# A change to a kernel

A Trainium2 kernel in raw Bass. Each change is traced through the code before it is run; then its result is given, and at the end why.

## The inputs

From the reference program:

~~~python
kernel_name = 'mk_gnn_resnorm_d1_gnn_r32_c59dbb'
_drawn_inputs = setup_inputs
def setup_inputs(seed: int=0):
    np.random.seed(seed)
    _w = jnp.asarray
    def _rec_inputs():
        import jax
        import jax.numpy as jnp
        _gk = jax.random.key(seed)
        x = -0.0003713 + 1 * jax.random.normal(jax.random.fold_in(_gk, 1), (3125, 256), jnp.float32)
        src = jax.random.randint(jax.random.fold_in(_gk, 2), (50000,), 0, 3125, jnp.int32)
        dst = jax.random.randint(jax.random.fold_in(_gk, 3), (50000,), 0, 3125, jnp.int32)
        _o = jnp.argsort(dst, stable=True)
        src = src[_o]
        dst = dst[_o]
        edge_type_8 = jax.random.randint(jax.random.fold_in(_gk, 12), (50000,), 0, 8, jnp.int32)
        return (x, src, dst, edge_type_8)
    x, src, dst, edge_type_8 = _rec_inputs()
    def _L0_gnn_setup():
        import jax, jax.numpy as jnp
        import numpy as np
        N, E = (50000, 25000)
        IN = HID = OUT = 256
        K = 3
        def _gcn_norm(edge_index, num_nodes):
            row, col = (edge_index[0], edge_index[1])
            deg = jax.ops.segment_sum(jnp.ones((edge_index.shape[1],), jnp.float32), col, num_segments=num_nodes)
            dis = jnp.where(deg > 0, jax.lax.rsqrt(jnp.maximum(deg, 1.0)), 0.0)
            return dis[row] * dis[col]
        def _tagconv(x, src, dst, norm, W, b):
            out = x @ W[0]
            h = x
            for k in range(1, K + 1):
                msg = norm[:, None] * h[src]
                h = jax.ops.segment_sum(msg, dst, num_segments=x.shape[0])
                out = out + h @ W[k]
            return out + b
        key = jax.random.key(seed)
        ks = jax.random.split(key, 9)
        s = 0.02
        return {'x': jax.random.normal(ks[0], (N, IN), dtype=jnp.float32), 'edge_index': jax.random.randint(ks[1], (2, E), 0, N, dtype=jnp.int32), 'edge_type': jax.random.randint(ks[2], (E,), 0, 8, dtype=jnp.int32), 'W1': jax.random.normal(ks[3], (K + 1, IN, HID), dtype=jnp.float32) * s, 'b1': jnp.zeros((HID,), dtype=jnp.float32), 'W2': jax.random.normal(ks[4], (K + 1, HID, HID), dtype=jnp.float32) * s, 'b2': jnp.zeros((HID,), dtype=jnp.float32), 'W3': jax.random.normal(ks[5], (K + 1, HID, OUT), dtype=jnp.float32) * s, 'b3': jnp.zeros((OUT,), dtype=jnp.float32)}
    _L0_gnn_all = _L0_gnn_setup()
    _L0_gnn_in = {k: v for k, v in _L0_gnn_all.items() if k in ('W1', 'b1', 'W2', 'b2', 'W3', 'b3')}
    del _L0_gnn_all
    return {'x': x, 'src': src, 'dst': dst, 'edge_type_8': edge_type_8, 'L0_gnn_W1': _L0_gnn_in['W1'], 'L0_gnn_b1': _L0_gnn_in['b1'], 'L0_gnn_W2': _L0_gnn_in['W2'], 'L0_gnn_b2': _L0_gnn_in['b2'], 'L0_gnn_W3': _L0_gnn_in['W3'], 'L0_gnn_b3': _L0_gnn_in['b3']}
def setup_inputs(seed=0):
    import zlib
    import numpy as np
    out = dict(_drawn_inputs(seed))
    spreads = {'L0_gnn_b1': (0.0, 0.544), 'L0_gnn_b2': (0.0, 0.1), 'L0_gnn_b3': (0.0, 0.1)}
    factors = {'L0_gnn_W1': 3.608}
    for name, (base, spread) in spreads.items():
        noise = np.random.default_rng([zlib.crc32(name.encode()), seed]).standard_normal(out[name].shape)
        drawn = base * np.exp(spread * noise) if base else spread * noise
        out[name] = jnp.asarray(drawn.astype(out[name].dtype))
    for name, factor in factors.items():
        out[name] = (out[name] * factor).astype(out[name].dtype)
    return out
~~~

## The kernel

This version passes the check below. Parts that the changes do not touch are left out, as marked.

~~~python
from contextlib import ExitStack
import concourse.bass as bass
from concourse import mybir
P = 128
N = 3125
E = 50000
F = 256
NT = 25
NP = NT * P
TAIL = N - (NT - 1) * P
EVEN = TAIL // 16 * 16
WIN = 128
GRAN = 16
GD = 5
GS = 4
GW = GS * GD
TD = 19
ND = TD * P
DENSE = [*range(TD), NT - 1]
TAILAT = (NT - 1) * P
BH = GS * -(-ND // GW)
BT = TAILAT // GD
NTB = -(-N // GD) - BT
NW = BH + NTB
NG = -(-NW // GS)
NC = BH * GD
TC = TAILAT - BT * GD
NQ = 3
QW = 5
QK = -(-BH // P)
HALF = 64
GH = 32
GV = 5
PG = 2
PW = PG * GV
PF = PW - 1
NPAIR = -(-(N - ND) // (PG * GH))
NE = NPAIR * PW
NR = NE + NTB
# ... lines 40 to 42 left out
WG = WIN // GRAN
FULL = (GV - 1) * WG
# ... lines 45 to 49 left out
HP = 125
HN = N // HP
HV = HN + 1
KQ = 2
QB = 2 * QW + 1
MID = (GD - 1) / 2
VALID = MID * MID + 0.5
KEYS = NT * GD
BV = 8
NB = -(-NW // BV)
NO = 3
CST = 22
SPREAD = 17
RULED = 24
# ... lines 64 to 70 left out
AQ = (0, 1)
VL = 2
RB = 4
SC = 64.0
SV = 16.0
# ... lines 76 to 93 left out
def schedule():
# ... lines 95 to 99 left out
    for L in range(3):
        for k in (2, 1, 0):
            done, at, turned, fresh = [], 0, 0, []
            steps = FIRST if (L, k) == (0, 2) else LAST if (L, k) == (2, 0) else STEPS
            for i, t in enumerate(DENSE):
# ... lines 105 to 117 left out
                at = steps.get(i, at)
# ... lines 119 to 140 left out
    slots, use, before = list(range(NFIRST)), {}, {}
# ... lines 142 to 149 left out
        before[b] = n
    return out
def general_path(nc, x, edges, Ws, bb, vd, out, A8, bank, cst, dg, w, g, lnb, identf, onesf, S, s_msg):
    line = []
    region = A8[:, :, :].rearrange("p a b -> p (a b)")
    at = [0]
# ... lines 156 to 198 left out
    def deg_pe(e, i, n0):
        e.wait_ge(S["s_lp"], i + n0 + 1)
        e.matmul(DG[:, 0:NT], oh[:, 0:P], oh[:, P:P + NT], start=False, stop=False,
                 skip_group_check=True).then_inc(S["s_ld"], 1)
# ... lines 203 to 234 left out
    for L in range(3):
# ... lines 236 to 242 left out
        for k in (2, 1, 0):
            for q in range(NQ):
# ... lines 245 to 262 left out
                def hop_pe(e, i, n0, ms=s_msg[loops[0] - 1], tiles=tiles, accs=accs):
                    e.wait_ge(S["s_lp"], 2 * i + n0 + n0 - NCH + 2)
                    e.wait_ge(ms, i * 16 + 16)
                    for n, t in enumerate(tiles):
                        mm = e.matmul(accs[t], oh[:, n * P:(n + 1) * P], msg, start=False, stop=False,
                                      skip_group_check=True)
# ... lines 269 to 367 left out
def bass_tag_gnn_layernorm(nc, x, table, heads, edges, Ws, bs, vd, vh, out):
# ... lines 369 to 391 left out
                free_of[(L, k, st)] = ("s_ps", pe_no[(L, k, tile_of(st))] + 1)
    order = {(L, k): sorted(range(NT), key=lambda t: pe_no[(L, k, t)]) for L in range(3) for k in range(4)}
    vbuf = {(L, k): (L + 3 - k) % 2 for L in range(3) for k in (3, 2, 1)}
    with ExitStack() as ctx:
# ... lines 396 to 402 left out
        AT = sb("AT", [P, NT, TC + HALF], F16)
        V = [sb(f"V{i}", [P, NT, 512], F16) for i in range(2)]
        SG = sb("SG", [P, NE, GH], F8)
        KS = sb("KS", [P, NR], I32)
        KD = sb("KD", [P, NR], F16)
        found = sb("found", [4 * NPAIR, 1], F32)
        less = sb("less", [4 * NPAIR, 1], F32)
        per = sb("per", [NR, 8], F32)
        mid = sb("mid", [NR, 2], F32)
        tk = sb("tk", [P, 5, NTB], F32)
        GB = sb("GB", [P, NSLOT, 512], F16)
# ... lines 414 to 416 left out
        identf = sb("identf", [P, P], F32)
# ... lines 418 to 427 left out
        dg = sb("dg", [P, 8, NT], F32)
        cst = sb("cst", [P, 5, NT], F32)
# ... lines 430 to 437 left out
        onesf = sb("onesf", [P, 2], F32)
# ... lines 439 to 445 left out
        OB = w1[:, 0:NO * P * BV].rearrange("p (r u j v) -> p r u j v", r=NO, u=BV // VL, v=VL)
# ... lines 447 to 450 left out
        v0 = V[0][:, :, :].rearrange("p a b -> p (a b)")
        g1 = gT[:, :, :, :, :].rearrange("p a b c d -> p (a b c d)")
        gb = GB[:, :, :].rearrange("p a b -> p (a b)")
        U2 = HV // VL
        OH = v0[0:HP, 6400:6400 + HV * HALF].rearrange("p (u j v) -> p u j v", u=U2, v=VL)
        OQ = v0[0:HP, 8192:8192 + HV * QB].rearrange("p (u j v) -> p u j v", u=U2, v=VL)
# ... lines 457 to 463 stand in the diff
        m_low, m_from, m_past = (gb[0:HALF, 512 + 2 * P * i:512 + 2 * P * (i + 1)].bitcast(F32) for i in range(3))
        G = g1[:, 8960:8960 + 4 * P * (QW + 1)].bitcast(I32).rearrange("p (q s e) -> p q s e", q=QW + 1, s=2)
        wf, tf = (z[:, :, :].rearrange("p a b -> p (a b)") for z in (w, t1))
        gf = v0[:, 10240:10240 + 2 * P * QW].bitcast(F32)
        hI, hm, hp, hq = (tf[0:HP, 32 * i:32 * i + HV].bitcast(I32) for i in range(4))
        hpf, hqf, hs = (tf[0:HP, 128 + 16 * i:128 + 16 * i + HV // 2].bitcast(F16) for i in range(3))
        upto = tf[0:HALF, 192:192 + QB]
        bank = [ps(f"pb{i}", [P, 512], F32) for i in range(8)]
# ... lines 472 to 482 left out
            if before:
                user[e] = before[-1]
        last_init = max(e for e in range(NT) if bank_of[e] > 4)
        PB = [bank[bank_of[e]] for e in range(len(p_of))]
        TB = bank[3:5]
# ... lines 488 to 494 stand in the diff
        t2 = w[:, 2:4, :]
        s_xl = [sem(f"s_xl{i}") for i in range(RB)]
        s_x = [sem(f"s_x{i}") for i in range(len(XC) - 1)]
        s_ol = [sem(f"s_ol{i}") for i in range(RB)]
        s_msg = [sem(f"s_msg{i}") for i in range(9 * NQ)]
# ... lines 500 to 503 left out
        general = general_path(nc, x, edges, Ws, bb, vd, out, A8, bank, cst, dg, w, g, lnb, identf, onesf, S, s_msg)
# ... lines 505 to 512 left out
        def _(sp):
            def landed():
                for i in range(RB):
                    sp.wait_ge(s_ol[i], 16 * (len(range(i, NT, RB)) + (i == (NT - 1) % RB)))
            def store(n):
                t = order[(2, 0)][n]
                sp.wait_ge(S["s_o"], n + 1)
                if t == NT - 1:
                    sp.dma_start(out[t * P:t * P + EVEN, :], g[0:EVEN, n % RB, :]).then_inc(s_ol[n % RB], 16)
                    sp.dma_start(out[t * P + EVEN:N, :], g[EVEN:TAIL, n % RB, :]).then_inc(s_ol[n % RB], 16)
                    return
                sp.dma_start(out[t * P:t * P + rows(t), :], g[0:rows(t), n % RB, :]).then_inc(s_ol[n % RB], 16)
            def keep(L, k, n):
                t = order[(L, k)][n]
                b = vbuf[(L, k)]
                sp.wait_ge(S["s_v"], v_no[(L, k, t)] + 1)
                if t < NT - 1:
                    sp.dma_start(vh[b][t * P:t * P + P, :], V[b][:, t, :]).then_inc(s_vd[b], 16)
                    return
                sp.dma_start(vh[b][t * P:t * P + HALF, 0:F], V[b][0:HALF, t, 0:F]).then_inc(s_vd[b], 16)
                sp.dma_start(vh[b][t * P:t * P + HALF, F:512], V[b][HALF:P, t, 0:F]).then_inc(s_vd[b], 16)
            def fetch_w(m):
                i = m
                L, c, k = 1 + m // 8, m // 4 % 2, m % 4
                if m >= RB:
                    sp.wait_ge(S["s_wq"], m - RB + 1)
                sp.dma_start(xr[:, i % RB, :], Ws[L][k, c * P:(c + 1) * P, :]).then_inc(s_xl[i % RB], 16)
            def fetch_x(n):
                i = 16 + n
                t = order[(2, 0)][n]
                sp.wait_ge(*((S["s_wq"], 16 + n - RB + 1) if n < RB else (S["s_z"], n - RB + 1)))
                sp.dma_start(xr[0:rows(t), i % RB, :], x[t * P:t * P + rows(t), :]).then_inc(s_xl[i % RB], 16)
            sp.dma_start(hI[:, 0:HN], heads.rearrange("(p i) -> p i", i=HN)).then_inc(S["s_h"], 16)
            for c in range(2):
                sp.dma_start(Wraw[:, 4 * c:4 * c + 4, :], Ws[0][:, c * P:(c + 1) * P, :].rearrange("k f n -> f k n"))\
                  .then_inc(S["s_w"], 16)
            def fetch_first(c):
                a, b = XC[c], XC[c + 1]
                if b == NT:
                    sp.dma_start(XT[a][0:TAIL, :], x[a * P:N, :]).then_inc(s_x[c], 16)
                    return
                at = 256 * a + 4096 if a < 9 else 256 * (a - 9)
                sp.dma_start(v1.bitcast(F32)[:, at:at + F * (b - a)].rearrange("p (t n) -> p t n", n=F),
                             x[a * P:b * P, :].rearrange("(t p) n -> p t n", p=P)).then_inc(s_x[c], 16)
            for c in range(3):
# ... lines 558 to 563 stand in the diff
                fetch_first(c)
            for n in range(NT):
                keep(0, 3, n)
            for m in range(RB):
                fetch_w(m)
            for L, k in HOPS[:-1]:
# ... lines 570 to 583 left out
            ending(sp, "sp", landed)
        @block.gpsimd
        def _(pool):
            iota = dict(channel_multiplier=0, allow_small_or_imprecise_dtypes=True)
            pool.memset(ones16[:, :], 1.0).then_inc(S["s_cst"], 1)
            pool.iota(iotaB, pattern=[[1, P], [0, VL]], base=0, **iota).then_inc(S["s_cst"], 1)
            pool.iota(iotaQ, pattern=[[1, QB], [0, VL]], base=0, **iota).then_inc(S["s_cst"], 1)
            pool.memset(gb[0:HALF, 512:512 + 6 * P].bitcast(F32), 1.0).then_inc(S["s_cst"], 1)
            pool.wait_ge(S["s_cst"], 4)
            pool.affine_select(out=m_low, in_=m_low, compare_op=ALU.is_gt, fill=0.0, base=0,
                               pattern=[[1, P]], channel_multiplier=-1).then_inc(S["s_cst"], 1)
            pool.affine_select(out=m_from, in_=m_from, compare_op=ALU.is_ge, fill=0.0, base=0,
                               pattern=[[-1, P]], channel_multiplier=1).then_inc(S["s_cst"], 1)
            pool.affine_select(out=m_past, in_=m_past, compare_op=ALU.is_gt, fill=0.0, base=-HALF,
                               pattern=[[1, P]], channel_multiplier=-1).then_inc(S["s_cst"], 1)
            pool.wait_ge(S["s_cst"], 5)
            pool.affine_select(out=m_low, in_=m_low, compare_op=ALU.is_ge, fill=0.0, base=HALF,
                               pattern=[[-1, P]], channel_multiplier=1).then_inc(S["s_cst"], 1)
            for j, (step, first) in enumerate(((PG * GH, ND), (PG * GH, ND + PG * GH), (PG * GH, ND + GH),
                                               (GD, BT * GD))):
                pool.iota(iotaG[:, NPAIR * j:NPAIR * (j + 1), :], pattern=[[step, NPAIR], [0, VL]], base=first - JZ,
                          **iota).then_inc(S["s_cst"], 1)
            pool.iota(thr[:, 0, :], pattern=[[GD * P, QW]], base=0, channel_multiplier=GD,
                      allow_small_or_imprecise_dtypes=True).then_inc(S["s_cst"], 1)
            pool.memset(identf[:, :], 0.0).then_inc(S["s_cst"], 1)
            pool.wait_ge(S["s_cst"], 14)
            pool.tensor_scalar(thr[:, 1, :], thr[:, 0, :], MID, 0.0, ALU.add, ALU.add).then_inc(S["s_cst"], 1)
            pool.affine_select(out=identf[:, :], in_=identf[:, :], compare_op=ALU.not_equal, fill=1.0, base=0,
                               pattern=[[-1, P]], channel_multiplier=1).then_inc(S["s_cst"], 1)
            pool.iota(thS[:, :], pattern=[[-2, GD + 1]], base=GD, **iota).then_inc(S["s_cst"], 1)
            pool.memset(places, 0.0).then_inc(S["s_pl5"], 1)
            pool.wait_ge(S["s_pl5"], 1)
            pool.affine_select(out=places, in_=places, compare_op=ALU.not_equal, fill=1.0, base=GD - 1,
                               pattern=[[-1, GD * P + GD - 1]], channel_multiplier=GD).then_inc(S["s_pl5"], 1)
# ... lines 618 to 621 left out
            pool.memset(less[:, :], -1.0).then_inc(S["s_pc"], 1)
            pool.wait_ge(S["s_pc"], 1)
            pool.affine_select(out=less[:, :], in_=less[:, :], compare_op=ALU.is_ge, fill=-float(FULL), base=NPAIR - 1,
                               pattern=[[0, 1]], channel_multiplier=-1).then_inc(S["s_pc"], 1)
            pool.wait_ge(S["s_pc"], 2)
            pool.affine_select(out=less[:, :], in_=less[:, :], compare_op=ALU.is_ge, fill=-1.0, base=2 * NPAIR - 1,
                               pattern=[[0, 1]], channel_multiplier=-1).then_inc(S["s_pc"], 1)
            pool.memset(mine, 0.0).then_inc(S["s_pc"], 1)
            pool.memset(rules, 0.0).then_inc(S["s_pc"], 1)
            pool.memset(onesf[:, :], 1.0).then_inc(S["s_cst"], 1)
# ... lines 632 to 642 stand in the diff
            def picked(z, j, n, width, value=1.0):
                pool.affine_select(out=z, in_=z, compare_op=ALU.not_equal, fill=value, base=-NPAIR * j,
                                   pattern=[[-1, n], [0, width]], channel_multiplier=1).then_inc(S["s_pc"], 1)
            picked(to[:, 0], 0, NPAIR, PW)
            picked(to[:, 1], 2, NPAIR, PW)
            picked(to[:, 2, :, 0:GV - 1], 0, NPAIR, GV - 1)
            picked(to[:, 2, :, GV + 1:PW], 1, NPAIR, GV - 1)
            picked(mine[:, 2, NE:NR].unsqueeze(2), 3, NTB, 1)
            picked(to[:, 3, :, GV - 1:GV], 0, NPAIR, 1, -float(GRAN))
            picked(to[:, 3, :, GV:GV + 1], 1, NPAIR, 1, float(GRAN))
            pool.iota(place, pattern=[[1, P]], base=0, **iota).then_inc(S["s_pc"], 1)
            for n, many in enumerate((float(E), 0.0, 15.0, float(E))):
                pool.memset(want[:, n:n + 1], many).then_inc(S["s_cst"], 1)
            steps5 = 0
            def done5(ins):
                nonlocal steps5
# ... lines 659 to 664 stand in the diff
                done5(pool.tensor_scalar(idx[0:NR, QW:QW + 1], mid[:, 0:1], per[:, 0:1], per[:, 6:7], ALU.mult,
                                         ALU.add))
                pool.indirect_dma_start(G[0:NR, QW, :, :].rearrange("p s e -> p (s e)"), None, table[:, :],
                                        bass.IndirectOffsetOnAxis(ap=idx[0:NR, QW:QW + 1], axis=0))\
                    .then_inc(s_gl[QW], 16)
            def place_edges():
                pool.wait_ge(S["s_pc"], RULED + 1)
                done5(pool.tensor_scalar(mid[:, 1:2], mid[:, 0:1], per[:, 1:2], per[:, 7:8], ALU.mult, ALU.add))
                done5(pool.tensor_scalar(place, place, per[:, 2:3], mid[:, 1:2], ALU.mult, ALU.add))
                done5(pool.tensor_scalar(place, place, -1.0, 0.0, ALU.max, ALU.min))
                done5(pool.tensor_scalar(place, place, OUTSIDE, per[:, 3:4], ALU.mult, ALU.subtract))
            def pass_edges():
                pool.wait_ge(S["s_ki"], QK // KQ)
                pool.wait_ge(s_gl[QW], 16)
                pool.tensor_copy(wf[0:NR, 0:P], G[0:NR, QW, 0, :]).then_inc(S["s_k5"], 1)
                done5(pool.tensor_copy(wf[0:NR, P:2 * P], G[0:NR, QW, 1, :]))
                pool.tensor_tensor(wf[0:NR, P:2 * P], wf[0:NR, P:2 * P], place, ALU.add).then_inc(S["s_k5"], 1)
            pool.wait_ge(S["s_cs"], 1)
            for t in range(NT):
                if t in XC:
                    pool.wait_ge(s_x[XC.index(t)], 16)
                if t >= RB:
# ... lines 687 to 692 stand in the diff
            for h, (L, k) in enumerate(HOPS):
                pool.wait_ge(s_vd[vbuf[(L, k + 1)]], 16 * (NT + 1) * (h // 2 + 1))
                was = None
                for st in range(NST):
                    for d, p in fetches(st):
                        slot, _, before = RING[NGA * h + d]
                        if before is not None:
                            hop, earlier = divmod(before, NGA)
                            key = (*HOPS[hop], step_of[earlier])
                            if key != was:
                                name, count = free_of[key]
                                pool.wait_ge(S[name], count)
                            was = key
# ... lines 706 to 710 left out
        def _(act):
            act.wait_ge(S["s_cst"], 1)
# ... lines 713 to 715 left out
            for c in range(2):
                act.activation(hl[:, 4 * c:4 * c + 4, 0:F], Wraw[:, 4 * c:4 * c + 4, :], ACT.Copy,
                               scale=SV).then_inc(S["s_whi"], 1)
                act.wait_ge(S["s_whi"], c + 1)
                act.activation(Wsc[:, 4 * c:4 * c + 4, :], hl[:, 4 * c:4 * c + 4, 0:F], ACT.Copy,
                               scale=SC).then_inc(S["s_wp"], 1)
            act.wait_ge(S["s_cst"], 17)
# ... lines 723 to 728 left out
            act.wait_ge(S["s_gc"], 1)
            act.wait_ge(S["s_pc"], 3)
            act.activation(found[:, :], bank[1][0:4 * NPAIR, 0:1], ACT.Relu, bias=less[:, :]).then_inc(S["s_cp5"], 1)
            act.wait_ge(S["s_cst"], 18)
            act.activation(lnb[:, 1, 0:2], onesf[:, :], ACT.Sqrt)
            act.wait_ge(S["s_dg"], 1)
            act.activation(dg[:, 2, :], dg[:, 1, :], ACT.Sqrt).then_inc(S["s_sq"], 1)
# ... lines 736 to 741 stand in the diff
                z, at = (A8, gi * GW) if gi * GW < NC else (AT, gi * GW - NC)
                to = z[:, :, at:at + n * GD]
                act.activation(to.rearrange("p a (g w) -> p a g w", w=GD),
                               BB[gi % 2][:, 0:n * KEYS].rearrange("p (g a w) -> p a g w", a=NT, w=GD),
                               ACT.Copy, saturate=False).then_inc(S["s_ev"], 1)
            def last_rows(i):
                act.wait_ge(S["s_ev"], groups_of(i)[-1] + 1)
                if i == TD:
                    act.wait_ge(S["s_at0"], 1)
                    act.activation(AT[HALF:P, NT - 1, :], AT[0:HALF, NT - 1, :], ACT.Copy,
                                   scale=1.0 / SC).then_inc(S["s_at"], 1)
                    return
                act.activation(A8[HALF:P, NT - 1, i * P:(i + 1) * P], A8[0:HALF, NT - 1, i * P:(i + 1) * P], ACT.Copy,
                               scale=1.0 / SC, saturate=False).then_inc(S["s_at"], 1)
# ... lines 756 to 761 left out
            was = None
            for it in trailing(SCHED, 0, 2):
                for gi in EARLY.get(was, ()):
                    columns(gi)
                    if gi == groups_of(0)[-1]:
                        last_rows(0)
# ... lines 768 to 776 stand in the diff
                    continue
                if it[0] == "A":
                    if it[1] + 1 < len(DENSE):
                        last_rows(it[1] + 1)
                    continue
                if it[0] == "T":
# ... lines 783 to 785 left out
                    act.activation(gT[:, t, :, 0, :], TB[j % 2][:, 0:F].rearrange("p (c m) -> p c m", c=2),
                                   ACT.Copy, scale=1.0 / SC).then_inc(S["s_th"], 1)
# ... lines 788 to 790 left out
                if what == "V":
                    v = v_no[(L, k, t)]
                    act.wait_ge(S["s_d1"], e + 1)
                    r = P if t < NT - 1 else HALF
                    act.activation(V[vbuf[(L, k)]][0:r, t, 0:F], PB[e][0:r, 0:F], ACT.Copy,
                                   scale=1.0 / SC).then_inc(S["s_a2"], 1)
                    n = n_of[(L, k, t)]
                    if k == 1 and L < 2 and n < 8:
# ... lines 799 to 804 left out
                        act.activation(high, xr[:, i % RB, :], ACT.Copy, scale=SV).then_inc(S["s_wi"], 1)
                        act.wait_ge(S["s_wi"], 2 * m + 1)
                        if m >= 2:
                            act.wait_ge(S["s_wq"], m - 1)
                        act.activation(w[:, 2 + n % 2, :], high, ACT.Copy, scale=SC).then_inc(S["s_wi"], 1)
                    continue
                act.wait_ge(S["s_ps"], e + 1)
                if e >= RB:
                    act.wait_ge(S["s_d1"], e - RB + 1)
# ... lines 814 to 820 left out
                act.activation(t1[0:r, e % RB, :], lo, ACT.Copy, scale=sc).then_inc(S["s_a1"], 1)
# ... lines 822 to 835 left out
        def _(pe):
            def emptied(was):
                if was[1] > 0:
                    pe.wait_ge(S["s_v"], v_no[was] + 1)
                else:
                    pe.wait_ge(S["s_d1"], pe_no[was] + 1)
            def build(gi):
# ... lines 843 to 846 left out
                for k in range(min(GS, NW - gi * GS)):
                    vis = GS * gi + k
                    b = vis // BV
                    if k == 0 or vis % BV == 0:
                        pe.wait_ge(S["s_ob"], 2 * b + 2)
                    mm = pe.matmul(BB[gi % 2][:, k * KEYS:(k + 1) * KEYS], OB[:, b % NO, vis % BV // VL, :, vis % VL],
                                   OK[:, b % NO, vis % BV // VL, :, vis % VL], start=(k == 0), stop=True, skip_group_check=True)
                mm.then_inc(S["s_vis"], 1)
            pe.wait_ge(S["s_cst"], 1)
            for i in range(HN):
                pe.wait_ge(S["s_oh"], 2 + (i >= 2 * (U2 // 2)))
                mm = pe.matmul(bank[0][0:HALF, 0:QB], OH[:, i // VL, :, i % VL], OQ[:, i // VL, :, i % VL],
                               start=(i == 0), stop=(i == HN - 1), skip_group_check=True)
            mm.then_inc(S["s_cnt"], 1)
            pe.wait_ge(S["s_cst"], 8)
            pe.wait_ge(S["s_up"], 1)
            for n, (m, a) in enumerate(((m_low, 1), (m_from, 0), (m_past, 2))):
                mm = pe.matmul(bank[7][:, 0:QW], m, upto[:, a:a + 2 * QW - 1:2], start=(n == 0), stop=(n == 2),
                               skip_group_check=True)
            mm.then_inc(S["s_cnt"], 1)
            pe.wait_ge(S["s_og"], 1)
            for i in range(HN):
                mm = pe.matmul(bank[1][0:4 * NPAIR, 0:1], OG[:, i // VL, :, i % VL], ones16[0:HP, 0:1], start=(i == 0),
                               stop=(i == HN - 1), skip_group_check=True)
            mm.then_inc(S["s_gc"], 1)
            pe.wait_ge(S["s_pl5"], 2)
            pe.wait_ge(S["s_dw"], 3)
            for b in range(GD):
                for i in range(GD):
                    at = P * b - i + GD - 1
# ... lines 877 to 882 stand in the diff
                pe.wait_ge(S["s_kb"], c)
                pe.wait_ge(S["s_ka"], c)
                for m in range(2):
                    for q in range(KQ):
                        at = 2 * KQ * P * c + KQ * P * m + P * q
# ... lines 888 to 906 stand in the diff
                for m in range(2):
                    mm = pe.transpose(TB[1][:, m * P:m * P + NR], wf[0:NR, m * P:(m + 1) * P],
                                      identf[0:NR, 0:NR])
                mm.then_inc(S["s_t5"], 1)
            pe.wait_ge(S["s_wl"], 2)
            def tail(L, k, acc):
                t, at = NT - 1, (NT - 1) * P
                hi, lo = acc[0:HALF, 0:F], acc[HALF:P, 0:F]
                for c in range(2):
                    pe.matmul(hi, gT[:, t, c, 0, 0:HALF], Whl[:, L % 2, c, k, 0:F], start=(c == 0),
                              stop=(k == 3 and c == 1), skip_group_check=True)
                    pe.matmul(lo, gT[:, t, c, 0, 0:HALF], Whl[:, L % 2, c, k, F:512], start=(c == 0), stop=False,
                              skip_group_check=True)
                for c in range(2):
                    mm = pe.matmul(lo, gT[:, t, c, 1, 0:HALF], Whl[:, L % 2, c, k, 0:F], start=False,
                                   stop=(k == 3 and c == 1), skip_group_check=True)
                return mm
            def project(L, k, t, acc):
                for c in range(2):
                    pe.matmul(acc[:, :], gT[:, t, c, 0, :], Whl[:, L % 2, c, k, :], start=(c == 0), stop=False,
                              skip_group_check=True)
                    mm = pe.matmul(acc[:, F:512], gT[:, t, c, 1, :], Whl[:, L % 2, c, k, 0:F], start=False,
                                   stop=(k == 3 and c == 1), skip_group_check=True)
                return mm
            def gather(L, k, st):
# ... lines 932 to 937 left out
                for j, (d, p) in enumerate(multiplied(st)):
# ... lines 939 to 942 left out
                    mm = pe.matmul(acc[GH * j:GH * j + GH, :], SG[:, p, :], GB[:, slot, :], start=False,
                                   stop=last_step(st), skip_group_check=True)
                mm.then_inc(S["s_ps" if last_step(st) else "s_gm"], 1)
            def work(it, within={}):
# ... lines 947 to 949 left out
                if it[0] == "T":
# ... lines 951 to 960 left out
                    for c in range(2):
                        mm = pe.transpose(TB[j % 2][:, c * P:(c + 1) * P], g[:, j % RB, c * P:(c + 1) * P],
                                          identf[:, :])
                    mm.then_inc(S["s_tp"], 1)
# ... lines 965 to 970 left out
                if (L, k, t) == (0, 3, 0):
                    pe.wait_ge(S["s_cp5"], 2)
# ... lines 973 to 978 left out
                if L and (k, t) == (3, 0):
                    pe.wait_ge(S["s_wq"], 8 * L)
# ... lines 981 to 983 left out
                mm = tail(L, k, acc) if t == NT - 1 else project(L, k, t, acc)
                if k < 3 and t == NT - 1:
# ... lines 986 to 988 left out
                    for a in range(NT - 1):
                        pe.matmul(acc[0:HALF, 0:F], AT[:, a, TC:TC + HALF], src[:, a, 0:F], start=False, stop=False,
                                  skip_group_check=True)
                        pe.matmul(acc[HALF:P, 0:F], AT[:, a, TC:TC + HALF], src[:, a, F:512], start=False,
                                  stop=(a == NT - 2), skip_group_check=True)
                    mm = pe.matmul(acc[0:HALF, 0:F], AT[:, NT - 1, TC:TC + HALF], src[:, NT - 1, 0:F], start=False,
                                   stop=True, skip_group_check=True)
                elif k < 3:
# ... lines 997 to 1000 left out
                    for n, a in enumerate(order[(L, k + 1)] if t == 0 else range(NT)):
# ... lines 1002 to 1010 left out
                        if a < NT - 1:
                            mm = pe.matmul(acc[:, :], A8[:, a, t * P:(t + 1) * P], src[:, a, :], start=False,
# ... lines 1013 to 1016 left out
                        mm = pe.matmul(acc[:, 0:F], A8[:, a, t * P:(t + 1) * P], src[:, a, 0:F], start=False,
                                       stop=(n == NT - 1), skip_group_check=True)
                mm.then_inc(S["s_ps"], 1)
# ... lines 1020 to 1022 left out
            def reckon(L, k, t):
                if (L, k, n_of[(L, k, t)]) == (2, 0, 13):
                    pe.wait_ge(S["s_ck"], 1)
                    pe.transpose(CB[0:15, 0:P], chk[:, 0:15], identf[:, :]).then_inc(S["s_pk"], 1)
                if (L, k, n_of[(L, k, t)]) == (2, 0, 19):
                    pe.wait_ge(S["s_ck"], 2)
                    pe.matmul(CB[0:1, 128:130], onesf[:, 0:1], chk[:, 15:17], start=True, stop=True)
                    pe.matmul(CB[0:1, 130:131], onesf[0:15, 0:1], chk[0:15, 21:22], start=True, stop=True)
                    pe.matmul(CB[0:1, 131:132], onesf[:, 0:1], chk[:, 22:23], start=True,
                              stop=True).then_inc(S["s_pk"], 1)
            within, hop_over = {}, False
            for it in SCHED:
                k, t = (3, it[2]) if it[0] == "T" else it[2:]
                hop_over = (k, t) == (0, NT - 2) if k < 3 else hop_over
                if k == 3 and it[1] == 0 and t >= AHEAD + 2 * (it[0] == "T"):
                    within.setdefault(t - AHEAD - 2 * (it[0] == "T"), []).append(it)
                elif k == 3 and it[1] > 0 and hop_over:
                    within.setdefault(LATER[sum(map(len, within.values()))], []).append(it)
                elif it[0] == "P" and (k, t) == (2, 0):
                    work(it, within)
                    within = {}
                else:
                    work(it)
# ... lines 1046 to 1052 stand in the diff
        @block.vector
        def _(dve):
            kk = 0
            def link(ins):
                nonlocal kk
                kk += 1
# ... lines 1059 to 1064 left out
            dve.tensor_scalar(hp, hm, 14, HALF - 1, ALU.logical_shift_right, ALU.bitwise_and).then_inc(S["s_hs"], 1)
# ... lines 1066 to 1070 left out
            dve.tensor_scalar(hs, hI, float(-JZ), 0.0, ALU.add, ALU.add).then_inc(S["s_hs"], 1)
            dve.wait_ge(S["s_cst"], 3)
# ... lines 1073 to 1083 left out
            dve.tensor_copy(upto, bank[0][0:HALF, 0:QB]).then_inc(S["s_up"], 1)
            dve.wait_ge(S["s_cnt"], 2)
            dve.tensor_scalar(idx[:, 0:QW], bank[7][:, 0:QW], -1.0, 0.0, ALU.add, ALU.max).then_inc(S["s_idx"], 1)
            dve.wait_ge(S["s_cst"], 12)
# ... lines 1088 to 1091 left out
            for c in range(2):
                dve.wait_ge(S["s_wp"], c + 1)
# ... lines 1094 to 1100 left out
            def degrees(q):
                for i in range(GD):
                    at = 3072 + (GD * (q - len(AQ)) + i) * P
# ... lines 1104 to 1106 left out
            def keyed(c, half):
# ... lines 1108 to 1120 left out
                dve.scalar_tensor_tensor(part(tf, 2 * n * c), sq, VALID, kf, ALU.max, ALU.add).then_inc(S["s_ki"], 1)
            def kept(c):
                n = KQ * P
                dve.wait_ge(S["s_kt"], c + 1)
                dve.tensor_scalar(KKb[:, n * c:n * (c + 1)], TB[0][:, 0:n], MID - VALID, None,
                                  ALU.add).then_inc(S["s_kb"], 1)
            dve.wait_ge(S["s_cst"], 15)
# ... lines 1128 to 1130 left out
            for q in range(len(AQ), QW):
                if q == QW - 1:
                    dve.wait_ge(S["s_sg"], len(AQ) * (GD + 1))
                    link(dve.tensor_tensor(cD[:, :, :], cS[:, :, 0:GD], cS[:, :, 1:GD + 1], ALU.subtract))
                    dve.tensor_scalar(dgw[:, 0:len(AQ), :], cD[:, :, :], 0.5, None, ALU.mult).then_inc(S["s_dw"], 1)
                distance(q)
                last = degrees(q)
            last.then_inc(S["s_dw"], 1)
            dve.wait_ge(S["s_dw"], 2)
            dve.tensor_copy(dgh[:, :, :], dgw[:, :, :]).then_inc(S["s_dw"], 1)
            keyed(0, 1)
            keyed(1, 0)
            nd = 0
            def dl_(ins):
                nonlocal nd
                nd += 1
                ins.then_inc(S["s_dd"], 1)
                dve.wait_ge(S["s_dd"], nd)
# ... lines 1149 to 1159 stand in the diff
            nb = 0
            def onehots(gi):
                nonlocal nb
                while nb < NB and BV * nb <= GS * (gi + 1) - 1:
                    if nb == 0:
                        dve.wait_ge(S["s_kb"], QK // KQ)
# ... lines 1166 to 1168 left out
                    at = slice(BV * nb, BV * (nb + 1))
                    U = BV // VL
                    kb, kk_ = (z[:, at].rearrange("p (u v) -> p u v", v=VL).unsqueeze(2) for z in (KBb, KKb))
                    dve.tensor_tensor(OB[:, nb % NO], iotaB.unsqueeze(1).broadcast_to([P, U, P, VL]),
                                      kb.broadcast_to([P, U, P, VL]), ALU.is_equal).then_inc(S["s_ob"], 1)
                    dve.tensor_tensor(OK[:, nb % NO], iotaB[:, 0:KEYS, :].unsqueeze(1).broadcast_to([P, U, KEYS, VL]),
# ... lines 1175 to 1190 stand in the diff
                    dve.wait_ge(S["s_s5"], 2)
# ... lines 1192 to 1198 stand in the diff
                nonlocal nst
                dve.tensor_reduce(stat[:, col:col + 1], ap, axis, ALU.max,
                                  apply_absolute_value=True).then_inc(S["s_st"], 1)
                nst += 1
            def verdict(part):
                if part == 0:
# ... lines 1205 to 1207 left out
                else:
                    dve.wait_ge(S["s_pk"], 2)
                    dl_(dve.tensor_copy(chk[0:1, 24:28], CB[0:1, 128:132]))
                    dl_(dve.tensor_tensor(chk[0:1, 28:32], chk[0:1, 24:28], want[:, 0:4], ALU.not_equal))
                    dve.tensor_reduce(flag[:, 0:1], chk[0:1, 28:32], AX.X, ALU.max).then_inc(S["s_flag"], 1)
            def verdict_maxima():
                assert nam == NAM
                dve.wait_ge(S["s_st"], nst)
                dl_(dve.tensor_reduce(chk[:, 0:12], stat[:, 0:12 * NT].rearrange("p (m t) -> p m t", t=NT), AX.X,
                                      ALU.max))
                dl_(dve.tensor_copy(chk[:, 12:15], stat[:, 12 * NT:12 * NT + 3]))
                dl_(dve.tensor_reduce(chk[:, 15:16], dg[:, 0, :], AX.X, ALU.add))
                n = NHOP * PW
                kd, inside = KD[:, 0:n], t1[:, 0, 0:n]
                dl_(dve.tensor_scalar(inside, kd, 0.0, None, ALU.is_ge))
                dl_(dve.scalar_tensor_tensor(t1[:, 0, P:P + n], kd, float(GH), inside, ALU.is_lt, ALU.mult))
# ... lines 1224 to 1229 left out
            def verdict_ranges():
                dve.wait_ge(S["s_pk"], 1)
                dl_(dve.tensor_reduce(chk[0:15, 18:19], CB[0:15, 0:P], AX.X, ALU.max))
                dl_(dve.tensor_scalar(chk[0:15, 19:20], chk[0:15, 18:19], LOW, None, ALU.is_ge))
                dl_(dve.tensor_scalar(chk[0:15, 20:21], chk[0:15, 18:19], HIGH, None, ALU.is_le))
                dve.tensor_tensor(chk[0:15, 21:22], chk[0:15, 19:20], chk[0:15, 20:21],
                                  ALU.mult).then_inc(S["s_ck"], 1)
            def turned():
                dve.wait_ge(S["s_t5"], 1)
                dve.tensor_copy(KS[:, :], TB[1][:, 0:NR]).then_inc(S["s_s5"], 1)
                dve.tensor_copy(KD[:, :], TB[1][:, P:P + NR]).then_inc(S["s_s5"], 1)
            def tail_keys():
                s_, d_ = KS[:, NE:NR], KD[:, NE:NR]
# ... lines 1243 to 1247 left out
                link(dve.tensor_scalar(dl, d_, -MID, -float(HALF), ALU.add, ALU.max))
                link(dve.tensor_copy(KBb[:, BH:NW], bi))
                link(dve.tensor_tensor(sq, dl, dl, ALU.mult))
                link(dve.scalar_tensor_tensor(kf, ai, float(GD), dl, ALU.mult, ALU.add))
                link(dve.scalar_tensor_tensor(dl, sq, VALID, kf, ALU.max, ALU.add))
# ... lines 1253 to 1258 stand in the diff
                    turned()
                was = it
                if it[0] == "B":
                    onehots(it[1])
                    continue
# ... lines 1264 to 1269 left out
                if it[0] == "T":
# ... lines 1271 to 1273 left out
                    dve.scalar_tensor_tensor(gT[:, t, :, 1, :], gT[:, t, :, 0, :], -SC,
                                             TB[j % 2][:, 0:F].rearrange("p (c m) -> p c m", c=2),
                                             ALU.mult, ALU.add).then_inc(S["s_tl"], 1)
# ... lines 1277 to 1289 left out
                if what == "V":
                    dve.wait_ge(S["s_a2"], v + 1)
# ... lines 1292 to 1295 left out
                    dve.scalar_tensor_tensor(lo, vb[0:r, t, 0:F], -SC, hi, ALU.mult,
                                             ALU.add).then_inc(S["s_v"], 1)
# ... lines 1298 to 1304 left out
                    if k == 1 and L < 2 and n < 8:
                        m = n + 8 * L
                        dve.wait_ge(S["s_wi"], 2 * m + 2)
                        dve.scalar_tensor_tensor(Whl[:, (L + 1) % 2, n // 4, n % 4, F:512],
                                                 xr[:, m % RB, :], SV * SC, w[:, 2 + n % 2, :], ALU.mult,
                                                 ALU.subtract).then_inc(S["s_wq"], 1)
# ... lines 1311 to 1320 left out
                if k > 0:
                    if (L, k) == (0, 1):
                        largest(v_no[(0, 3, t)], vb[:, t, 0:F], AX.X)
                    dve.wait_ge(S["s_a1"], e + 1)
                    dve.scalar_tensor_tensor(hi, hi, cst[0:r, 1, t:t + 1], lt, ALU.mult,
                                             ALU.add).then_inc(S["s_d1"], 1)
                elif L < 2:
                    j = t_no[(L + 1, t)]
                    dve.wait_ge(S["s_a1"], e + 1)
                    dl_(dve.scalar_tensor_tensor(t2[0:r, n % 2, :], bb[0:r, L, :], cst[0:r, 2, t:t + 1],
                                                 lt, ALU.mult, ALU.add))
                    dve.scalar_tensor_tensor(we, hi, SC / SV, t2[0:r, n % 2, :], ALU.mult,
                                             ALU.add).then_inc(S["s_d1"], 1)
                    dve.wait_ge(S["s_d1"], e + 1)
                    dve.wait_ge(S["s_tp"], j - RB + 1)
                    dve.tensor_scalar(g[0:r, j % RB, :], we, 0.0, None, ALU.max).then_inc(S["s_g"], 1)
                else:
                    if n in (10, 16, 21):
                        verdict((n - 10) // 5)
                    for m in (0, 1) if n == 0 else (n + 1,) if n < NT - 1 else ():
                        z, i = rows(order[(2, 0)][m]), 16 + m
                        dve.wait_ge(s_xl[i % RB], 16 * (i // RB + 1))
                        dve.tensor_tensor(t2[0:z, m % 2, :], xr[0:z, i % RB, :], bb[0:z, 2, :],
                                          ALU.add).then_inc(S["s_z"], 1)
# ... lines 1345 to 1350 left out
                    dve.tensor_tensor(y, y, t2[0:r, n % 2, :], ALU.add).then_inc(S["s_d1"], 1)
# ... lines 1352 to 1370 left out
def kernel(**inputs):
# ... lines 1372 to 1381 left out
    at = _np.arange(0, E, GRAN)[:, None] + _np.arange(WIN)[None, :]
# ... lines 1383 to 1400 left out
~~~

## The check

Each version is built for the chip and then run in the instruction-level simulator with its race detector on. The run must end, and the outputs must be finite and agree with the reference within bounds. A version can fail by a data race, a semaphore race, a deadlock, NaN or inf, wrong values, a read of memory that it has not written, or a refusal by the build. The simulator fills memory that was never written with NaN and refuses most reads of bytes that still belong to an earlier tile. The race detector takes semaphore waits and drains, with what follows from them, as order. Queue order serves between TensorE's matmuls and transposes, except in the row-tile case below; on another engine it does not order a compute instruction's write after an earlier compute instruction's read, whatever the distance. It also counts as data races, when nothing orders them, two engines on one PSUM bank and 32-partition quadrant, reads included; two matmuls from different row tiles of one tiling mode into one bank and quadrant; and two Pool instructions in which different Q7 cores both read or both write the same 16 partitions, the cores being counted from each operand's start partition. A wait on an engine's compute instruction covers its earlier compute instructions. Most reads of SBUF or PSUM bytes last written under another tensor's name are refused, padding included.

## Change 1, to the kernel above

~~~diff
--- before.py
+++ after.py
@@ -457,7 +457,8 @@
         OG = v0[0:HP, 8704:8704 + HV * 4 * NPAIR].rearrange("p (u j v) -> p u j v", u=U2, v=VL)
         iotaQ = gb[:, 0:QB * VL].rearrange("p (j v) -> p j v", v=VL)
         iotaG = gb[:, 64:64 + 4 * NPAIR * VL].rearrange("p (j v) -> p j v", v=VL)
-        rules = gb[0:1, 2048:2048 + 12 * NR].bitcast(F32).rearrange("p (d r) -> p d r", r=NR)
+        rules = gb[0:1, 2048:2048 + 16 * NR].bitcast(F32).rearrange("p (d r) -> p d r", r=NR)
+        ruled = gb[0:8, 5632:5632 + 2 * NR].bitcast(F32)
         place = gb[0:NR, 4096:4096 + 2 * P].bitcast(F32)
         mine = gb[0:4 * NPAIR, 4608:4608 + 8 * NR].bitcast(F32).rearrange("p (j r) -> p j r", r=NR)
         places = gb[:, 1344:1344 + GD * P + GD - 1]
@@ -488,7 +489,7 @@
         CB = bank[3]
         BB = bank[5:7]
         names = ("s_h s_w s_b s_cst s_cnt s_idx s_wk s_ki s_kt s_kb s_ka s_hs s_oh s_up s_og s_gc s_vis s_ev "
-                 "s_ob s_dw s_pl5 s_wq s_wi s_deg s_dg s_sq s_cs s_whi s_wp s_ps s_a1 s_d1 s_a2 "
+                 "s_ob s_dw s_pl5 s_rl s_wq s_wi s_deg s_dg s_sq s_cs s_whi s_wp s_ps s_a1 s_d1 s_a2 "
                  "s_v s_gx s_g s_tp s_th s_tl s_z s_ln s_sd s_o s_dd s_st s_ck s_pk s_flag s_turn s_lp "
                  "s_ld s_pl s_at s_at0 s_sg s_dl s_pc s_ps5 s_cp5 s_k5 s_t5 s_s5 s_gm s_nr s_wl").split()
         S = {n: sem(n) for n in names}
@@ -558,6 +559,8 @@
                 fetch_first(c)
             for L in range(3):
                 sp.dma_start(bb[:, L, :], bs[L].rearrange("(a n) -> a n", a=1).broadcast_to([P, F])).then_inc(S["s_b"], 16)
+            sp.wait_ge(S["s_pc"], SPREAD)
+            sp.dma_start(ruled, rules).then_inc(S["s_rl"], 16)
             sp.wait_ge(S["s_dw"], 2)
             sp.wait_ge(S["s_wl"], 2)
             for c in range(3, len(XC) - 1):
@@ -632,11 +635,11 @@
             by = rules[:, :, 0:NE].rearrange("p d (u m) -> p d u m", m=PW)
             to = mine[:, :, 0:NE].rearrange("p j (u m) -> p j u m", m=PW)
             pool.wait_ge(S["s_pc"], 5)
-            for d, a, b in ((0, 1, 1), (1, GRAN, -GRAN), (2, 1, -1), (5, -GRAN * FULL, -1)):
+            for d, a, b in ((0, 1, 1), (1, GRAN, -GRAN), (2, 1, -1), (7, -GRAN * FULL, -1)):
                 pool.memset(by[:, d, :, GV - 1], float(a)).then_inc(S["s_pc"], 1)
                 pool.memset(by[:, d, :, GV], float(b)).then_inc(S["s_pc"], 1)
-            pool.iota(by[:, 4, :, 0:GV - 1], pattern=[[0, NPAIR], [WG, GV - 1]], base=0, **iota).then_inc(S["s_pc"], 1)
-            pool.iota(by[:, 4, :, GV + 1:PW], pattern=[[0, NPAIR], [WG, GV - 1]], base=0, **iota).then_inc(S["s_pc"], 1)
+            pool.iota(by[:, 6, :, 0:GV - 1], pattern=[[0, NPAIR], [WG, GV - 1]], base=0, **iota).then_inc(S["s_pc"], 1)
+            pool.iota(by[:, 6, :, GV + 1:PW], pattern=[[0, NPAIR], [WG, GV - 1]], base=0, **iota).then_inc(S["s_pc"], 1)
             pool.iota(rules[:, 3, 0:NE].rearrange("p (g v) -> p g v", v=GV), pattern=[[GH, NE // GV], [0, GV]],
                       base=ND, **iota).then_inc(S["s_pc"], 1)
             pool.iota(rules[:, 3, NE:NR], pattern=[[GD, NTB]], base=BT * GD, **iota).then_inc(S["s_pc"], 1)
@@ -659,6 +662,15 @@
                 steps5 += 1
                 ins.then_inc(S["s_ps5"], 1)
                 pool.wait_ge(S["s_ps5"], steps5)
+            def factors():
+                pool.wait_ge(S["s_dg"], 4)
+                done5(pool.tensor_scalar(dg[:, 4, :], dg[:, 0, :], 1.0, 0.0, ALU.min, ALU.add))
+                done5(pool.tensor_tensor(cst[:, 0, :], dg[:, 3, :], dg[:, 4, :], ALU.mult))
+                pool.tensor_scalar(cst[:, 1, :], cst[:, 0, :], SC, 0.0, ALU.mult, ALU.add).then_inc(S["s_cs"], 1)
+                pool.tensor_scalar(cst[:, 3, :], dg[:, 5, :], 2.0 / SV, 0.0, ALU.mult, ALU.add).then_inc(S["s_cs"], 1)
+                pool.tensor_scalar(cst[:, 4, :], dg[:, 5, :], 2.0 / (SV * SC), 0.0, ALU.mult,
+                                   ALU.add).then_inc(S["s_cs"], 1)
+                pool.memset(AT[:, :, TC + TAIL:TC + HALF], 0.0).then_inc(S["s_at0"], 1)
             def fetch_edges():
                 pool.wait_ge(S["s_cp5"], 2)
                 done5(pool.tensor_scalar(mid[:, 0:1], per[:, 4:5], float(FULL), per[:, 5:6], ALU.add, ALU.min))
@@ -687,6 +699,8 @@
                     pool.wait_ge(S["s_tp"], t - RB + 1)
                 pool.tensor_scalar(g[:, t % RB, :], XT[t], cst[:, 2, t:t + 1], 0.0, ALU.mult,
                                    ALU.add).then_inc(S["s_gx"], 1)
+                if t == RB - 1:
+                    factors()
                 if t in MEANWHILE:
                     (fetch_edges, place_edges, pass_edges)[MEANWHILE.index(t)]()
             pool.wait_ge(S["s_s5"], 2)
@@ -736,6 +750,9 @@
             for c in range(QK // KQ):
                 act.wait_ge(S["s_kt"], c + 1)
                 act.activation(KBb[:, KQ * P * c:KQ * P * (c + 1)], TB[1][:, 0:KQ * P], ACT.Copy).then_inc(S["s_ka"], 1)
+                if c == 0:
+                    act.wait_ge(S["s_gc"], 2)
+                    act.activation(per[:, :], bank[0][0:NR, 0:8], ACT.Copy).then_inc(S["s_cp5"], 1)
             def columns(gi):
                 n = min(GS, NW - gi * GS)
                 act.wait_ge(S["s_vis"], gi + 1)
@@ -768,9 +785,7 @@
                 if was == ("T", 0, 1):
                     columns(0)
                     columns(1)
-                    act.wait_ge(S["s_gc"], 2)
-                    act.activation(per[:, :], bank[0][0:NR, 0:8], ACT.Copy).then_inc(S["s_cp5"], 1)
-                    act.wait_ge(S["s_cs"], 2)
+                    act.wait_ge(S["s_cs"], 4)
                 was = it
                 if it[0] == "B":
                     columns(it[1])
@@ -877,6 +892,15 @@
                     mm = pe.matmul(bank[7][:, b:b + GD * (QW - 1) + 1:GD], places[:, at:at + P], dgh[:, :, i],
                                    start=(b == 0 and i == 0), stop=(i == GD - 1), skip_group_check=True)
             mm.then_inc(S["s_deg"], 1)
+            def selected():
+                pe.wait_ge(S["s_rl"], 16)
+                pe.matmul(bank[0][0:NR, 0:8], ruled, identf[0:8, 0:8], start=True, stop=False, skip_group_check=True)
+                pe.wait_ge(S["s_pc"], RULED)
+                pe.wait_ge(S["s_cp5"], 1)
+                for j in range(4):
+                    mm = pe.matmul(bank[0][0:NR, 4 + j:5 + j], mine[:, j, :], found[:, :], start=False, stop=(j == 3),
+                                   skip_group_check=True)
+                mm.then_inc(S["s_gc"], 1)
             pe.wait_ge(S["s_cst"], 16)
             for c in range(QK // KQ):
                 pe.wait_ge(S["s_ki"], c + 1)
@@ -888,19 +912,7 @@
                         mm = pe.transpose(TB[m][:, q * P:(q + 1) * P], tf[:, at:at + P], identf[:, :])
                 mm.then_inc(S["s_kt"], 1)
                 if c == 0:
-                    pe.wait_ge(S["s_pc"], SPREAD)
-                    pe.wait_ge(S["s_cst"], 18)
-                for d in range(3 * c, 3 * c + 3):
-                    at = d + 2 * (d > 3)
-                    pe.matmul(bank[0][0:NR, at:at + 1], rules[:, d, :], onesf[0:1, 0:1], start=(d == 0), stop=(d < 4),
-                              skip_group_check=True)
-            def selected():
-                pe.wait_ge(S["s_pc"], RULED)
-                pe.wait_ge(S["s_cp5"], 1)
-                for j in range(4):
-                    mm = pe.matmul(bank[0][0:NR, 4 + j:5 + j], mine[:, j, :], found[:, :], start=False, stop=True,
-                                   skip_group_check=True)
-                mm.then_inc(S["s_gc"], 1)
+                    selected()
             def turned():
                 pe.wait_ge(S["s_k5"], 2)
                 pe.wait_ge(S["s_tl"], t_no[(0, NT - 2)] + 1)
@@ -1046,7 +1058,6 @@
                 if it == ("T", 0, 1):
                     build(0)
                     build(1)
-                    selected()
                 for gi in EARLY.get(it, ()):
                     build(gi)
             ending(pe, "pe")
@@ -1149,11 +1160,14 @@
             dve.wait_ge(S["s_deg"], 1)
             dve.tensor_scalar(dg[:, 1, :], bank[7][:, 0:NT], 1.0, None, ALU.max).then_inc(S["s_dg"], 1)
             dve.tensor_copy(dg[:, 0, :], bank[7][:, 0:NT]).then_inc(S["s_dg"], 1)
+            dve.wait_ge(S["s_dg"], 1)
+            dve.reciprocal(dg[:, 3, :], dg[:, 1, :]).then_inc(S["s_dg"], 1)
             dve.wait_ge(S["s_sq"], 1)
             dl_(dve.reciprocal(dg[:, 5, :], dg[:, 2, :]))
             dl_(dve.tensor_tensor(dg[:, 6, :], dg[:, 5, :], dg[:, 1, :], ALU.mult))
             dl_(dve.tensor_tensor(dg[:, 7, :], dg[:, 6, :], dg[:, 2, :], ALU.add))
             dve.tensor_scalar(cst[:, 2, :], dg[:, 7, :], 0.5 * SC, None, ALU.mult).then_inc(S["s_cs"], 1)
+            dve.reciprocal(dg[:, 5, :], dg[:, 7, :]).then_inc(S["s_dg"], 1)
             keyed(1, 1)
             kept(0)
             kept(1)
@@ -1175,16 +1189,6 @@
                                       kk_.broadcast_to([P, U, KEYS, VL]), ALU.is_equal).then_inc(S["s_ob"], 1)
                     nb += 1
             onehots((BV - 1) // GS)
-            dve.wait_ge(S["s_dg"], 2)
-            dl_(dve.reciprocal(dg[:, 3, :], dg[:, 1, :]))
-            dl_(dve.tensor_scalar(dg[:, 4, :], dg[:, 0, :], 1.0, None, ALU.min))
-            dl_(dve.tensor_tensor(cst[:, 0, :], dg[:, 3, :], dg[:, 4, :], ALU.mult))
-            dl_(dve.tensor_scalar(cst[:, 1, :], cst[:, 0, :], SC, None, ALU.mult))
-            dl_(dve.reciprocal(dg[:, 5, :], dg[:, 7, :]))
-            dl_(dve.tensor_scalar(cst[:, 3, :], dg[:, 5, :], 2.0 / SV, None, ALU.mult))
-            dve.tensor_scalar(cst[:, 4, :], dg[:, 5, :], 2.0 / (SV * SC), None, ALU.mult).then_inc(S["s_cs"], 1)
-            dve.wait_ge(S["s_cst"], CST)
-            dve.memset(AT[:, :, TC + TAIL:TC + HALF], 0.0).then_inc(S["s_at0"], 1)
             def chosen(c):
                 p0, p1 = SGW * c, min(SGW * c + SGW, NE)
                 if c == 0:
@@ -1192,7 +1196,6 @@
                 dve.tensor_tensor(SG[:, p0:p1, :], iotaB[:, 0:GH, 0].unsqueeze(1).broadcast_to([P, p1 - p0, GH]),
                                   KD[:, p0:p1].unsqueeze(2).broadcast_to([P, p1 - p0, GH]),
                                   ALU.is_equal, saturate=False).then_inc(S["s_s5"], 1)
-            dve.wait_ge(S["s_cs"], 2)
             dve.wait_ge(S["s_b"], 48)
             nst = nam = 0
             def largest(col, ap, axis):
@@ -1253,6 +1256,8 @@
                 link(dve.tensor_scalar(KKb[:, BH:NW], dl, MID - VALID, None, ALU.add))
             was = None
             for it in trailing(SCHED, 4, 6):
+                if was == ("T", 0, 1):
+                    dve.wait_ge(S["s_cs"], 4)
                 if was in MARKS:
                     onehots(MARKS[was])
                 if was == ("P", 0, 3, NT - 2):
~~~

### Trace

1. Hunks in order.
- `rules` grows from 12*NR to 16*NR fp16 columns (8 rows); new view `ruled` is `gb[0:8, 5632:5632+2*NR]`.
- New semaphore `s_rl`.
- SP waits `s_pc` >= SPREAD and copies `rules` to `ruled`.
- Rule rows 4 and 5 become 6 and 7.
- Pool gains `factors()` (dg, cst, AT), called at t == RB-1.
- ACT: the `per` copy moves to after key chunk 0; its `s_cs` wait goes from 2 to 4.
- PE: the six rule matmuls become one in `selected()`, which moves from after T(0,1) to chunk 0.
- DVE: dg rows 3 and 5 come earlier, the cst block and AT memset go, and an `s_cs` >= 4 wait is placed after T(0,1).

2. Sizes. ND = 2432, so NPAIR = ceil(693/64) = 11 and NE = 110. BT = 614, NTB = 11, NR = 121. `rules` covers 2048..3984, below `place` at 4096. `places` ends at 1344+644 = 1988. `mine` ends at 4608+968 = 5576, and `ruled` is 5632..5874. No printed view overlaps. The end 5874 needs NSLOT >= 12; NSLOT's definition is left out, so the bound cannot be tested.

3. Is SPREAD enough for the DMA? `less` gives `s_pc` 1 to 3, `mine` 4, `rules` 5; eight memsets reach 13, the two WG iotas 15, the two row-3 iotas 17. SPREAD = 17 is the last write of `rules`. Rows 4 and 5 are zero from `pool.memset(rules, 0.0)`, so all eight rows are initialised. The DMA source is [1, 8, 121] on partition 0 and the destination is [8, 121]. Both hold 968 elements, both have slowest non-unit dim 8, and the source's later dims stay inside partition 0's row as the Trainium skill's SBUF page requires. Whether the builder accepts the differing rank is not printed. Only this DMA increments `s_rl`, and PE waits for the full 16.

4. Does the single matmul give the same columns? It yields out[r, c] = sum over k of ruled[k, r]*I[k, c] = ruled[c, r]. Old d = 4 and 5 went to columns 6 and 7 through `at = d + 2 * (d > 3)`; the new rows 6 and 7 land there. Columns 4 and 5 were overwritten by `mine` on clear bits; now zeros are written and `mine` adds onto them: same value. `start=True` is the first matmul in this bank use, and later ones have `start=False`, so no bits are lost. Columns 0..6 never see `stop=True`. The Trainium skill's PSUM page says last_mm has no effect, and `project` also leaves `acc[:, 0:F]` without a stop before its readers. Operands are fp32 on both sides and start at partition 0, as `mine` does, so they are not different row tiles of one mode. That closes the value question.

5. Operands of `selected()` on PE. `identf` is finished at `s_cst` 16 (4 setup, 4 selects, 4 iotas, thr, memset, thr1, select); `pe.wait_ge(S["s_cst"], 16)` precedes it. `mine` needs RULED = 24 = 17 + 7 picks, waited. `found` needs `s_cp5` >= 1, waited. The removed `s_cst` >= 18 covered `onesf`, read in `reckon`; the `onesf` memset precedes the picks on Pool, so `s_pc` >= 24 covers it. Bank 0 was last read by the DVE `upto` copy, and PE waited `s_up` >= 1.

6. Cycle through chunk 0? PE increments `s_kt` to 1, then needs `s_rl`, `s_pc` 24 and `s_cp5` 1. ACT issues `found` before the key loop, needing `s_gc` 1, which PE gave earlier; its sqrt needs `s_dg` 1 after `s_deg`, also earlier on PE. ACT then raises `s_ka` to 1 and waits `s_gc` 2 from `selected()`. PE chunk 1 needs `s_ka` 1 and `s_kb` 1; DVE's `kept(0)` needs only `s_kt` 1. SP waits only for Pool setup; lines 618-621 there are left out, but the printed setup waits are on Pool's own semaphores. No cycle appears. PE's reuse of bank 0 is behind `pe.wait_ge(S["s_cp5"], 2)`.

7. `s_dg` counts: dg1, dg0, dg3, then the second dg5 reciprocal gives 4. All are on DVE. The dg3 read of dg1 is behind `s_dg` >= 1. The dg5 rewrite follows the dg6 read of dg5, closed by `dl_`, and dg7 was closed by `dl_` too. Pool waits 4, which covers dg0, dg3 and dg5. Pool writes dg4, untouched by the printed DVE lines.

8. `s_cs`: DVE gives 1; Pool gives three (cst 1, 3, 4), total 4. Pool waits `s_cs` >= 1 before its loop, so its increments cannot stand in for DVE's. cst0 is closed by `done5` before cst1 reads it. ACT and DVE wait for 4. `steps5` moves together with its own increments, so the extra two steps keep the count. The arithmetic matches the removed DVE lines; all operands are SBUF, legal for Pool.

9. Can `factors()` stall the kernel? It runs at t = 3, before any `s_tp` wait, which begins at t = 4. `s_dg` 4 needs ACT's sqrt and DVE, neither of which waits for g tiles there. ACT and DVE waiting on `s_cs` 4 after T(0,1) are therefore served. Does DVE read cst rows before T(0,1)? The T branch prints only gT and TB reads; cst scalars appear in the later branches, of which the `if k > 0` one serves the k = 3 projections too. The body of `trailing` is left out; likely T(0,1) still comes ahead of the first projection P(0,3,0), whose branch is the first to read cst.

10. AT memset on Pool. Columns are 2+53 = 55 up to 66; ACT's `columns` fills AT up to NTB*GD = 55, so they are disjoint. ACT's `last_rows(TD)` waits `s_at0` before copying the whole row, and its `s_at` carries the order on. The PE wait itself is in lines 986-988, left out and unchanged.

11. What did the removed DVE waits cover? `want` needs `s_cst` 22: Pool wrote it before `factors()`, so `s_cs` 4 covers it. dg0 in `verdict_maxima` is covered through Pool's `s_dg` wait. The removed `dl_` calls also drained earlier DVE work. `keyed(1, 0)` reads G, which lies in gT columns from 8960, rewritten by T steps at t >= 17. The `s_ki` of the later `keyed(1, 1)` is waited by PE chunk 1, and DVE waits on that chunk's `s_kt` in `kept(1)`. `kept` is drained by the `s_kb` wait in `onehots`. First `onehots` writes only OB and OK, whose reuse is not touched by the diff.

12. WAR on GB: the first gathers overwrite `rules` and `ruled`. The DMA read is followed by `s_rl`, the PE read by `s_gc` 2, then `s_cp5` 2, which Pool's `fetch_edges` waits for. The ring gathers come later on Pool, so both reads are done.

13. The riskiest new access is the PE read of `ruled`, closed by `pe.wait_ge(S["s_rl"], 16)` behind SP's `s_pc` >= 17. What remains open is the rank of the DMA operands and NSLOT, neither shown to fail. The forecast is a pass.

Verdict before the run: it passes the check (chance of passing: 80 in 100).

### Result

The version passed the check. It also gave the right result on a Trainium2 chip.

## Why change 1 passed

A near version read memory that it had not written, or went out of bounds:

~~~text
RuntimeError: Attempt to read data for sbuf tensor dg (id: 33) accessed memory that's uninitialized
~~~

From that version to this one:

~~~diff
--- before.py
+++ after.py
@@ -665,4 +665,5 @@
             def factors():
                 pool.wait_ge(S["s_dg"], 4)
+                done5(pool.tensor_scalar(dg[:, 4, :], dg[:, 0, :], 1.0, 0.0, ALU.min, ALU.add))
                 done5(pool.tensor_tensor(cst[:, 0, :], dg[:, 3, :], dg[:, 4, :], ALU.mult))
                 pool.tensor_scalar(cst[:, 1, :], cst[:, 0, :], SC, 0.0, ALU.mult, ALU.add).then_inc(S["s_cs"], 1)
@@ -1159,5 +1160,5 @@
             dve.wait_ge(S["s_deg"], 1)
             dve.tensor_scalar(dg[:, 1, :], bank[7][:, 0:NT], 1.0, None, ALU.max).then_inc(S["s_dg"], 1)
-            dve.tensor_scalar(dg[:, 4, :], bank[7][:, 0:NT], 1.0, None, ALU.min).then_inc(S["s_dg"], 1)
+            dve.tensor_copy(dg[:, 0, :], bank[7][:, 0:NT]).then_inc(S["s_dg"], 1)
             dve.wait_ge(S["s_dg"], 1)
             dve.reciprocal(dg[:, 3, :], dg[:, 1, :]).then_inc(S["s_dg"], 1)
~~~

The degree row `dg[:, 0, :]` has a reader far from the moved factor arithmetic: `verdict_maxima` issues `dl_(dve.tensor_reduce(chk[:, 15:16], dg[:, 0, :], AX.X, ALU.add))`. Row 0 therefore has to stay written although `cst` only needs the degree clamped to 1. This version keeps `dve.tensor_copy(dg[:, 0, :], bank[7][:, 0:NT])` as the second `s_dg` increment. Pool then waits `S["s_dg"], 4` in `factors()` and forms `dg[:, 4, :]` from row 0, both in SBUF.

The near version had DVE write the minimum from `bank[7]` straight into `dg[:, 4, :]` in place of that copy. The `s_dg` count stayed 4 and `cst[:, 0, :]` still had both inputs, but no printed line wrote row 0. The message names tensor `dg` and uninitialised memory. It does not name the instruction; the row sum in `verdict_maxima` is the likely reader, being the only printed read of row 0 left there. The deciding rule is the check's refusal to read unwritten memory.

The other exposed access is PE's read of `ruled`. `sp.wait_ge(S["s_pc"], SPREAD)`, with SPREAD equal to the 17 increments through the last rule write, orders the DMA. `pe.wait_ge(S["s_rl"], 16)` orders the matmul, and the Trainium skill's DMA page says a full 16 means all data landed.

The trace in hindsight. The forecast was right. Step 7 lists the four `s_dg` increments with row 0 among them, and step 11 names `verdict_maxima` as its later reader; together they cover the near version's fault. Step 13 ranks the `ruled` read as riskiest instead, and step 3 closes that one. Recounted: NR is 121, `rules` ends at 3984, `ruled` at 5874, `s_pc` reaches 17 and then 24, `s_cs` reaches 4, the AT memset covers columns 55 to 65. The result settles the doubts on NSLOT and on the differing DMA ranks. Step 9 rested on the unseen body of `trailing`, and step 10 on an unseen PE wait.

To carry over. When setup arithmetic moves to another engine and an intermediate is recomputed or folded away, list every remaining reader of each row of the shared tensor, including late verification code, and confirm that each row still has a writer; an unchanged semaphore count does not show it.
